# A change to a kernel

A Trainium2 kernel in Tile for eight cores. Each change is traced through the code before it is run; then its result is given, and at the end why.

## The inputs

From the reference program:

~~~python
kernel_name = 'mk_adaln_ffn_d1_seqx_r8_f404a4'
~~~

The reference program's inputs, by name, type and shape, before any split over the cores:

~~~text
x: bfloat16 [128, 32, 512]
cond_128: bfloat16 [128, 128]
fside_S_0: bfloat16 [32]
L0_cond_weight: bfloat16 [32, 8, 9]
L0_cond_c_weight: bfloat16 [32, 128]
L0_ffn_w_gate: bfloat16 [1376, 512]
L0_ffn_w_up: bfloat16 [1376, 512]
L0_ffn_w_down: bfloat16 [512, 1376]
~~~

## The kernel

This version passes the check below.

~~~python
import concourse.bass as bass
import concourse.tile as tile
from concourse import mybir
from concourse.libnrt import PhysicalAddress, get_dma_mask_from_physical
from concourse.replica_groups import logical_to_physical_core_id
BF = mybir.dt.bfloat16
F16 = mybir.dt.float16
F32 = mybir.dt.float32
ALU = mybir.AluOpType
ACTF = mybir.ActivationFunctionType
ET = mybir.EngineType
X = mybir.AxisListType.X
MAGIC = 1536.0
NT = 4
H = 512
INTER = 1376
PADI = 1408
CH = 43
CW = 8 * CH
KT = 11
KA = 6
CORES = ("core_a", "core_b", "hbm")
def input_shard_spec():
    return {
        "x": (CORES, None, None),
        "cond_128": (CORES, None),
        "L0_ffn_w_gate": (CORES, None),
        "L0_ffn_w_up": (CORES, None),
        "L0_ffn_w_down": (CORES, None),
    }
WAVES = [(0, 0, 512), (1, 0, 512), (2, 0, 256), (2, 256, 512), (3, 0, 256), (3, 256, 512)]
def kernel(tc, ins, outs):
    nc = tc.nc
    x, cond, fside = ins["x"], ins["cond_128"], ins["fside_S_0"]
    cw, ccw = ins["L0_cond_weight"], ins["L0_cond_c_weight"]
    wg, wu, wd = ins["L0_ffn_w_gate"], ins["L0_ffn_w_up"], ins["L0_ffn_w_down"]
    V, S, P, T = nc.vector, nc.scalar, nc.gpsimd, nc.tensor
    ov = outs[0][:, :, :].rearrange("(r t j) c l -> t (j c) r l", r=8, t=NT)
    with (
        tc.sbuf_pool(name="sb", bufs=1) as sb,
        tc.sbuf_pool(name="work", bufs=2) as wk,
        tc.psum_pool(name="ps", bufs=2) as ps,
    ):
        wl = [sb.tile([128, 8, 2 * 4 * CH], BF, name=f"wl{c}") for c in range(4)]
        wdl = sb.tile([128, 8, KT * 64], BF, name="wdl")
        rx = [sb.tile([128, 8, hi - lo], BF, name=f"rx{i}") for i, (_, lo, hi) in enumerate(WAVES)]
        with (
            tc.collective(
                replica_groups=[list(range(8))],
                shared_outs=[*[w[:] for w in wl], wdl[:], *[r[:] for r in rx]],
                sems=7 + len(WAVES),
            ) as cc,
            tc.manual_schedule(engines={ET.PE, ET.DVE, ET.Activation, ET.SP, ET.Pool}),
        ):
            wraw = sb.tile([86, 4, H], BF, name="wraw")
            x3 = sb.tile([96, 16, 520], BF, name="x3")
            wdraw = sb.tile([64, INTER], BF, name="wdraw")
            xt = sb.tile([128, NT, H], BF, name="xt")
            cwr = sb.tile([32, 8, 9], BF, name="cwr")
            condr = sb.tile([16, 128], BF, name="condr")
            ccr = sb.tile([32, 128], BF, name="ccr")
            biasw = sb.tile([128, 32], BF, name="biasw")
            def load_w(eng, w, a, gu):
                eng.dma_start(wraw[:, 2 * gu + a, :], w[86 * a : 86 * a + 86, :])
            def load_x(eng, t, n0, n1):
                eng.dma_start(
                    x3[32 * t : 32 * t + 32, n0:n1, 4 - t : 516 - t],
                    x[n0:n1, :, :].rearrange("n c l -> c n l"),
                )
            idf = sb.tile([128, 128], F32, name="idf")
            gmask = sb.tile([32, 4], F32, name="gmask")
            dummy = sb.tile([128, 1], F32, name="dummy")
            ones = sb.tile([128, 4], BF, name="ones")
            idb = sb.tile([128, 128], BF, name="idb")
            idh = sb.tile([128, 128], F16, name="idh")
            zer = sb.tile([128, H], BF, name="zer")
            V.memset(zer[:], 0.0)
            for t in range(3):
                rows = slice(32 * t, 32 * t + 32)
                V.memset(x3[rows, :, 0 : 4 - t], 0.0)
                V.memset(x3[rows, :, 516 - t : 520], 0.0)
            V.memset(dummy[:], 0.0)
            V.memset(biasw[:], 0.0)
            V.memset(ones[:], 1.0)
            load_w(nc.sync, wg, 0, 0)
            load_w(nc.scalar, wu, 0, 1)
            nc.scalar.dma_start(cwr[:], cw[:, :, :])
            load_x(nc.sync, 0, 0, 4)
            load_x(nc.sync, 1, 0, 4)
            S.activation(dummy[:], dummy[:], ACTF.Silu)
            load_x(nc.sync, 2, 0, 4)
            P.memset(gmask[:], 1.0)
            P.memset(idf[:], 0.0)
            P.affine_select(
                out=gmask[:], in_=gmask[:], compare_op=ALU.is_ge, fill=0.0, base=0,
                pattern=[[-8, 4]], channel_multiplier=1,
            )
            P.affine_select(
                out=idf[:], in_=idf[:], compare_op=ALU.not_equal, fill=1.0, base=0,
                pattern=[[-1, 128]], channel_multiplier=1,
            )
            P.affine_select(
                out=gmask[:], in_=gmask[:], compare_op=ALU.is_ge, fill=0.0, base=7,
                pattern=[[8, 4]], channel_multiplier=-1,
            )
            nc.gpsimd.dma_start(condr[:], cond[:, :])
            nc.gpsimd.dma_start(ccr[:], ccw[:, :])
            nc.gpsimd.dma_start(biasw[0:1, :], fside[:].rearrange("(a c) -> a c", a=1))
            for n0, n1 in ((4, 8), (8, 16)):
                for t in range(3):
                    load_x(nc.sync, t, n0, n1)
            load_w(nc.sync, wg, 1, 0)
            load_w(nc.sync, wu, 1, 1)
            V.tensor_copy(idb[:], idf[:])
            V.tensor_copy(idh[:], idf[:])
            wam = sb.tile([86, 2, 2], F32, name="wam")
            wsc = sb.tile([86, 2, 2], F32, name="wsc")
            winv = sb.tile([86, 2, 2], F32, name="winv")
            wq16 = sb.tile([86, 4, H], F16, name="wq16")
            wq = sb.tile([86, 4, H], BF, name="wq")
            mine = sb.tile([128, 4, 2, 4, CH], BF, name="mine")
            def w_max(p, gu):
                V.tensor_reduce(
                    wam[:, p, gu : gu + 1], wraw[:, 2 * gu + p, :], axis=X, op=ALU.max, apply_absolute_value=True
                )
            def w_scale(p):
                V.tensor_scalar(wsc[:, p, :], wam[:, p, :], 1.0 / 127.0, 1e-8, op0=ALU.mult, op1=ALU.max)
                V.reciprocal(winv[:, p, :], wsc[:, p, :])
            def w_round(p, gu, eng):
                a = 2 * gu + p
                if eng is S:
                    S.activation(wq16[:, a, :], wraw[:, a, :], ACTF.Copy, bias=MAGIC, scale=winv[:, p, gu : gu + 1])
                else:
                    eng.tensor_scalar(
                        wq16[:, a, :], wraw[:, a, :], winv[:, p, gu : gu + 1], MAGIC, op0=ALU.mult, op1=ALU.add
                    )
            def w_dequant(p, gu, eng):
                a = 2 * gu + p
                eng.tensor_scalar(
                    wq[:, a, :], wq16[:, a, :], -MAGIC, wsc[:, p, gu : gu + 1], op0=ALU.add, op1=ALU.mult
                )
            def w_transpose(p, gu, copy):
                a = 2 * gu + p
                pw = ps.tile([128, 4, 86], BF, tag="tp", name="pw")
                for k in range(4):
                    T.transpose(pw[:, k, :], wq[:, a, 128 * k : 128 * k + 128], idb[0:86, 0:86])
                src = pw[:].rearrange("p k (hf j) -> p hf k j", hf=2)
                copy(mine[:, 2 * p : 2 * p + 2, gu, :, :], src)
            def w_send(p):
                for c in (2 * p, 2 * p + 1):
                    cc.remote_dma_broadcast_einops(
                        wl[c][:], mine[:, c].rearrange("p g k j -> p (g k j)"),
                        remote_sem=cc.sems[c], local_sem=cc.sems[6], repeat="R p f -> S p R f",
                    )
                    cc.wait_inc(cc.sems[c], 16, acquire=[wl[c][:]])
            def keep_warm(n):
                warm = ps.tile([128, H], F32, tag="u", name="warm")
                for _ in range(n):
                    T.matmul(warm[:], zer[:, 0:128], zer[:], start=True, stop=True)
            w3 = sb.tile([96, 3, 32], BF, name="w3")
            wexp = sb.tile([32, 9, 4, 8], BF, name="wexp")
            ctT = sb.tile([128, 48], BF, name="ctT")
            ctx = sb.tile([128, NT], F32, name="ctx")
            def conv_weights():
                V.tensor_tensor(
                    wexp[:],
                    cwr[:].rearrange("o c t -> o t c").unsqueeze(2).broadcast_to([32, 9, 4, 8]),
                    gmask[:].unsqueeze(1).unsqueeze(3).broadcast_to([32, 9, 4, 8]),
                    op=ALU.mult,
                )
                p3 = ps.tile([96, 3, 32], BF, tag="dn", name="p3")
                for m in range(3):
                    T.transpose(
                        p3[:, m, :], wexp[:, 3 * m : 3 * m + 3].rearrange("o t g c -> o (t g c)"), idb[0:32, 0:32]
                    )
                S.copy(w3[:], p3[:])
            pcs = []
            def context_t():
                pc = ps.tile([128, 48], BF, tag="tp", name="pc")
                T.transpose(pc[:, 0:16], condr[:], idb[0:16, 0:16])
                T.transpose(pc[:, 16:48], ccr[:], idb[0:32, 0:32])
                pcs.append(pc)
            def context():
                S.copy(ctT[:], pcs[0][:])
                pctx = ps.tile([128, NT], F32, tag="u", name="pctx")
                cview = ctT[:, 0:16].rearrange("d (t j) -> d j t", j=4)
                for j in range(4):
                    T.matmul(pctx[32 * j : 32 * j + 32, :], ctT[:, 16:48], cview[:, j, :], start=True, stop=False)
                    T.matmul(pctx[32 * j : 32 * j + 32, :], biasw[:], ones[:], start=False, stop=True)
                S.copy(ctx[:], pctx[:])
            xam = sb.tile([128, NT], F32, name="xam")
            sx = sb.tile([128, NT], F32, name="sx")
            epsx = sb.tile([128, NT], F32, name="epsx")
            xinv = sb.tile([128, NT], F32, name="xinv")
            xqT = [sb.tile([128, 4, 128], BF, name=f"xqT{t}") for t in range(NT)]
            xq = [sb.tile([128, H], F16, name=f"xq{t}") for t in range(NT)]
            xc = [sb.tile([128, H], F32, name=f"xc{t}") for t in range(NT)]
            pcvs, pxs = {}, {}
            def conv(t):
                pcv = ps.tile([128, H], F32, tag=("dn", "g")[t // 2], name="pcv")
                pcvs[t] = pcv
                for m in range(3):
                    for j in range(4):
                        T.matmul(
                            pcv[32 * j : 32 * j + 32, :], w3[:, m, :], x3[:, 4 * t + j, 3 * m : 3 * m + 512],
                            start=(m == 0), stop=(m == 2),
                        )
            def x_bias(t):
                S.activation(xc[t][:], pcvs[t][:], ACTF.Identity, bias=ctx[:, t : t + 1])
            def x_max(t):
                V.tensor_reduce(xam[:, t : t + 1], xc[t][:], axis=X, op=ALU.max, apply_absolute_value=True)
            def x_scale(t):
                c1 = slice(t, t + 1)
                V.tensor_scalar(sx[:, c1], xam[:, c1], 1.0 / 127.0, 1e-8, op0=ALU.mult, op1=ALU.max)
            def x_recip(t):
                V.reciprocal(xinv[:, t : t + 1], sx[:, t : t + 1])
            def x_round(t, eng):
                eng.tensor_scalar(xq[t][:], xc[t][:], xinv[:, t : t + 1], MAGIC, op0=ALU.mult, op1=ALU.add)
            def x_transpose(t):
                px = ps.tile([128, 4, 128], F16, tag="tp", name="px")
                for k in range(4):
                    T.transpose(px[:, k, :], xq[t][:, 128 * k : 128 * k + 128], idh[:])
                pxs[t] = px
            def x_evac(t):
                S.activation(xqT[t][:], pxs[t][:], ACTF.Copy, bias=-MAGIC)
            dam = sb.tile([64, 1], F32, name="dam")
            dsc = sb.tile([64, 1], F32, name="dsc")
            dinv = sb.tile([64, 1], F32, name="dinv")
            dq16 = sb.tile([64, INTER], F16, name="dq16")
            dq = sb.tile([64, PADI], BF, name="dq")
            dmine = sb.tile([128, KT, 64], BF, name="dmine")
            def d_max():
                V.tensor_reduce(dam[:], wdraw[:], axis=X, op=ALU.max, apply_absolute_value=True)
            def d_scale():
                V.tensor_scalar(dsc[:], dam[:], 1.0 / 127.0, 1e-8, op0=ALU.mult, op1=ALU.max)
                V.reciprocal(dinv[:], dsc[:])
            def d_quant():
                P.tensor_scalar(dq16[:], wdraw[:], dinv[:], MAGIC, op0=ALU.mult, op1=ALU.add)
                P.tensor_scalar(
                    dq[:, 0:INTER].rearrange("p (c r j) -> p c r j", c=4, r=8),
                    dq16[:].rearrange("p (r c j) -> p c r j", c=4, r=8),
                    -MAGIC, dsc[:], op0=ALU.add, op1=ALU.mult,
                )
            def d_send():
                pd = ps.tile([128, KT, 64], BF, tag="dn", name="pd")
                for k in range(KT):
                    T.transpose(pd[:, k, :], dq[:, 128 * k : 128 * k + 128], idb[0:64, 0:64])
                S.copy(dmine[:], pd[:])
                cc.remote_dma_broadcast_einops(
                    wdl[:], dmine[:].rearrange("p k o -> p (k o)"), remote_sem=cc.sems[4], local_sem=cc.sems[6], repeat="R p f -> S p R f"
                )
                cc.wait_inc(cc.sems[4], 16, acquire=[wdl[:]])
            h = [sb.tile([128, PADI], F32, name=f"h{t}") for t in range(NT)]
            ham = sb.tile([128, NT, 4], F32, name="ham")
            pus, sgs = {}, {}
            def gu_g(c, t):
                wv = wl[c][:].rearrange("p r (g k j) -> p g k r j", g=2, k=4)
                pg = ps.tile([128, CW], F32, tag="g", name="pg")
                for k in range(4):
                    T.matmul(pg[:], xqT[t][:, k, :], wv[:, 0, k], start=(k == 0), stop=(k == 3))
                sg = wk.tile([128, CW], F32, name="sg")
                sgs[c, t] = (pg, sg)
            def gu_silu(c, t):
                pg, sg = sgs[c, t]
                S.activation(sg[:], pg[:], ACTF.Silu, scale=sx[:, t : t + 1])
            def gu_u(c, t):
                wv = wl[c][:].rearrange("p r (g k j) -> p g k r j", g=2, k=4)
                pu = ps.tile([128, CW], F32, tag="u", name="pu")
                for k in range(4):
                    T.matmul(pu[:], xqT[t][:, k, :], wv[:, 1, k], start=(k == 0), stop=(k == 3))
                pus[c, t] = pu
            def gu_mm(c, t):
                gu_g(c, t)
                gu_silu(c, t)
                gu_u(c, t)
            def gu_mul(c, t):
                V.tensor_tensor(h[t][:, CW * c : CW * c + CW], pus[c, t][:], sgs[c, t][1][:], op=ALU.mult)
            def gu_max(c, t):
                V.tensor_reduce(
                    ham[:, t, c : c + 1], h[t][:, CW * c : CW * c + CW], axis=X, op=ALU.max, apply_absolute_value=True
                )
            def gu(c, t):
                gu_mm(c, t)
                gu_mul(c, t)
                gu_max(c, t)
            hm = sb.tile([128, NT], F32, name="hm")
            hpre = sb.tile([128, NT], F32, name="hpre")
            hs = sb.tile([128, NT], F32, name="hs")
            hsc = sb.tile([128, NT], F32, name="hsc")
            hinv = sb.tile([128, NT], F32, name="hinv")
            hq = [wk.tile([128, PADI], F16, name="hq") for t in range(NT)]
            hT = [wk.tile([128, KT, 128], BF, name="hT") for t in range(NT)]
            def h_pre(t):
                c1 = slice(t, t + 1)
                V.tensor_reduce(hm[:, c1], ham[:, t, 0:3], axis=X, op=ALU.max)
                V.tensor_scalar(hpre[:, c1], hm[:, c1], 1.0 / 127.0, epsx[:, c1], op0=ALU.mult, op1=ALU.max)
            def h_scale(t):
                c1 = slice(t, t + 1)
                V.tensor_scalar(hs[:, c1], ham[:, t, 3:4], 1.0 / 127.0, hpre[:, c1], op0=ALU.mult, op1=ALU.max)
                V.reciprocal(hinv[:, c1], hs[:, c1])
            Q1, Q2 = 768, PADI
            def h_round(t):
                c1 = slice(t, t + 1)
                S.activation(hq[t][:, Q1:Q2], h[t][:, Q1:Q2], ACTF.Copy, bias=MAGIC, scale=hinv[:, c1])
                V.tensor_scalar(hq[t][:, 0:Q1], h[t][:, 0:Q1], hinv[:, c1], MAGIC, op0=ALU.mult, op1=ALU.add)
                V.tensor_tensor(hsc[:, c1], hs[:, c1], sx[:, c1], op=ALU.mult)
            pts = {}
            def h_transpose(t):
                tags = ("tp", "tp")
                for i, (lo, hi) in enumerate(((0, KA), (KA, KT))):
                    pt = ps.tile([128, KA, 128], F16, tag=tags[i], name="pt")
                    for k in range(lo, hi):
                        T.transpose(pt[:, k - lo, :], hq[t][:, 128 * k : 128 * k + 128], idh[:])
                    pts[t, i] = pt
            def h_evac_a(t):
                V.tensor_scalar(hT[t][:, 0:KA, :], pts[t, 0][:], MAGIC, 127.0, op0=ALU.subtract, op1=ALU.min)
            def h_evac_b(t):
                S.activation(hT[t][:, KA:KT, :], pts[t, 1][:, 0 : KT - KA, :], ACTF.Copy, bias=-MAGIC)
            dv = wdl[:].rearrange("p r (k o) -> p k r o", k=KT)
            dns = {}
            def down_mm(w, lo, hi):
                t, base, end = WAVES[w]
                if lo == base:
                    dns[w] = ps.tile([128, end - base], F32, tag="dn", name="dn")
                for k in range(KT):
                    T.matmul(
                        dns[w][:, lo - base : hi - base], hT[t][:, k, :], dv[:, k, lo // 64 : hi // 64, :],
                        start=(k == 0), stop=(k == KT - 1),
                    )
            def down(w):
                t, lo, hi = WAVES[w]
                down_mm(w, lo, hi)
                down_out(w)
            def down_out(w):
                t, lo, hi = WAVES[w]
                dn = dns[w]
                V.scalar_tensor_tensor(
                    rx[w][:, 0, :], dn[:], hsc[:, t : t + 1], xt[:, t, lo:hi], op0=ALU.mult, op1=ALU.add
                )
            def gather(w):
                t, lo, hi = WAVES[w]
                sem, sent = cc.sems[7 + w], cc.sems[5]
                for arm in tc.SwitchCoreId([ET.Pool, ET.SP], n=128):
                    rank = arm.logical % 8
                    base = arm.logical - rank
                    if rank == 0:
                        total = 0
                        for r in range(1, 8):
                            ph = logical_to_physical_core_id(base + r)
                            total += get_dma_mask_from_physical(ph, int(arm)).bit_count()
                        cc.wait_inc(sem, total, acquire=[rx[w][:, 1:8, :]])
                        nc.sync.dma_start(ov[t][:, :, lo:hi], rx[w][:])
                    else:
                        ph = logical_to_physical_core_id(base)
                        dst = PhysicalAddress.from_phys(ph)
                        mask = get_dma_mask_from_physical(int(arm), ph)
                        cc.remote_dma(
                            rx[w][:, rank, :], rx[w][:, 0, :], remote_sem=sem, local_sem=sent,
                            pid=dst.pnc, routing_id=dst.rid, dma_engine_mask=mask,
                        )
                        if w == len(WAVES) - 1:
                            cc.wait_inc(sent, len(WAVES) * mask.bit_count(), block_collective=True)
            keep_warm(8)
            w_max(0, 0)
            w_max(0, 1)
            conv_weights()
            context_t()
            w_scale(0)
            w_round(0, 0, V)
            w_round(0, 1, V)
            w_dequant(0, 0, V)
            w_dequant(0, 1, V)
            conv(0)
            context()
            x_bias(0)
            w_transpose(0, 0, V.tensor_copy)
            w_transpose(0, 1, S.copy)
            w_send(0)
            nc.gpsimd.dma_start(wdraw[:], wd[:, :])
            conv(1)
            x_bias(1)
            x_max(0)
            x_scale(0)
            conv(2)
            x_bias(2)
            x_recip(0)
            x_round(0, V)
            conv(3)
            x_bias(3)
            x_max(1)
            x_transpose(0)
            x_evac(0)
            x_scale(1)
            x_recip(1)
            x_round(1, P)
            x_max(2)
            x_scale(2)
            x_recip(2)
            x_round(2, P)
            gu_g(0, 0)
            x_transpose(1)
            x_evac(1)
            gu_silu(0, 0)
            gu_u(0, 0)
            x_max(3)
            x_scale(3)
            x_recip(3)
            x_round(3, P)
            w_max(1, 0)
            w_max(1, 1)
            w_scale(1)
            w_round(1, 0, P)
            w_round(1, 1, P)
            w_dequant(1, 0, P)
            w_dequant(1, 1, P)
            gu_mul(0, 0)
            gu_g(0, 1)
            x_transpose(2)
            x_evac(2)
            gu_silu(0, 1)
            gu_u(0, 1)
            gu_max(0, 0)
            gu_mul(0, 1)
            gu_g(0, 2)
            x_transpose(3)
            x_evac(3)
            gu_silu(0, 2)
            gu_u(0, 2)
            gu_max(0, 1)
            gu_mul(0, 2)
            gu_max(0, 2)
            gu(0, 3)
            w_transpose(1, 0, V.tensor_copy)
            w_transpose(1, 1, V.tensor_copy)
            w_send(1)
            d_max()
            d_scale()
            d_quant()
            V.tensor_scalar(epsx[:], xinv[:], 1e-8, None, op0=ALU.mult)
            V.memset(dq[:, INTER:PADI], 0.0)
            for t in range(NT):
                P.memset(h[t][:, INTER:PADI], 0.0)
            gu(1, 0)
            gu(1, 1)
            gu(1, 2)
            gu(1, 3)
            d_send()
            gu(2, 0)
            nc.gpsimd.dma_start(xt[:], x[:, :, :].rearrange("(t j) c l -> (j c) t l", t=NT))
            gu_mm(3, 0)
            h_pre(0)
            gu_mul(3, 0)
            gu_max(3, 0)
            gu_mm(2, 1)
            h_scale(0)
            h_round(0)
            gu_mul(2, 1)
            gu_max(2, 1)
            gu_mm(3, 1)
            h_pre(1)
            gu_mul(3, 1)
            gu_max(3, 1)
            h_transpose(0)
            gu_mm(2, 2)
            h_scale(1)
            h_evac_a(0)
            h_evac_b(0)
            h_round(1)
            gu_mul(2, 2)
            gu_max(2, 2)
            down(0)
            cc.wait_inc(cc.sems[6], 5 * nc.gpsimd.remote_dma_broadcast_local_sem_inc, block_collective=True)
            gather(0)
            gu_mm(3, 2)
            h_pre(2)
            gu_mul(3, 2)
            gu_max(3, 2)
            h_transpose(1)
            gu_mm(2, 3)
            h_evac_a(1)
            h_evac_b(1)
            h_scale(2)
            h_round(2)
            gu_mul(2, 3)
            gu_max(2, 3)
            down(1)
            gather(1)
            h_transpose(2)
            gu_mm(3, 3)
            h_evac_a(2)
            h_evac_b(2)
            h_pre(3)
            gu_mul(3, 3)
            gu_max(3, 3)
            h_scale(3)
            h_round(3)
            down(2)
            gather(2)
            down_mm(3, 256, 384)
            h_transpose(3)
            h_evac_a(3)
            h_evac_b(3)
            down_mm(3, 384, 512)
            down_out(3)
            gather(3)
            down(4)
            gather(4)
            down(5)
            gather(5)
~~~

## The check

Each version is built for the chip and then run in the instruction-level simulator with its race detector on. The run must end, and the outputs must be finite and agree with the reference within bounds. A version can fail by a data race, a semaphore race, a deadlock, NaN or inf, wrong values, a read of memory that it has not written, or a refusal by the build. The simulator fills memory that was never written with NaN and refuses most reads of bytes that still belong to an earlier tile. Tile gives a tile its slot at its first write; tiles of one tag take their slots in the order in which the code first writes them, while other ready work may be reordered; a deadlock over slots is found when the kernel is built.

## Change 1, to the kernel above

~~~diff
--- before.py
+++ after.py
@@ -109,8 +109,6 @@
             for n0, n1 in ((4, 8), (8, 16)):
                 for t in range(3):
                     load_x(nc.sync, t, n0, n1)
-            load_w(nc.sync, wg, 1, 0)
-            load_w(nc.sync, wu, 1, 1)
             V.tensor_copy(idb[:], idf[:])
             V.tensor_copy(idh[:], idf[:])
             wam = sb.tile([86, 2, 2], F32, name="wam")
@@ -119,10 +117,15 @@
             wq16 = sb.tile([86, 4, H], F16, name="wq16")
             wq = sb.tile([86, 4, H], BF, name="wq")
             mine = sb.tile([128, 4, 2, 4, CH], BF, name="mine")
-            def w_max(p, gu):
-                V.tensor_reduce(
+            def w_max(p, gu, eng=V):
+                eng.tensor_reduce(
                     wam[:, p, gu : gu + 1], wraw[:, 2 * gu + p, :], axis=X, op=ALU.max, apply_absolute_value=True
                 )
+            wf = sb.tile([86, 2, 256], BF, name="wf")
+            def w_fold(p):
+                P.tensor_tensor(wf[:], wraw[:, p:4:2, 0:256], wraw[:, p:4:2, 256:512], op=ALU.abs_max)
+            def w_max2(p):
+                V.tensor_reduce(wam[:, p, :], wf[:], axis=X, op=ALU.max)
             def w_scale(p):
                 V.tensor_scalar(wsc[:, p, :], wam[:, p, :], 1.0 / 127.0, 1e-8, op0=ALU.mult, op1=ALU.max)
                 V.reciprocal(winv[:, p, :], wsc[:, p, :])
@@ -139,15 +142,20 @@
                 eng.tensor_scalar(
                     wq[:, a, :], wq16[:, a, :], -MAGIC, wsc[:, p, gu : gu + 1], op0=ALU.add, op1=ALU.mult
                 )
-            def w_transpose(p, gu, copy):
+            pws = {}
+            def w_transpose(p, gu):
                 a = 2 * gu + p
                 pw = ps.tile([128, 4, 86], BF, tag="tp", name="pw")
                 for k in range(4):
                     T.transpose(pw[:, k, :], wq[:, a, 128 * k : 128 * k + 128], idb[0:86, 0:86])
-                src = pw[:].rearrange("p k (hf j) -> p hf k j", hf=2)
+                pws[p, gu] = pw
+            def w_evac(p, gu, hf, copy):
+                copy(mine[:, 2 * p + hf, gu, :, :], pws[p, gu][:, :, CH * hf : CH * hf + CH])
+            def w_evac2(p, gu, copy):
+                src = pws[p, gu][:].rearrange("p k (hf j) -> p hf k j", hf=2)
                 copy(mine[:, 2 * p : 2 * p + 2, gu, :, :], src)
-            def w_send(p):
-                for c in (2 * p, 2 * p + 1):
+            def w_send(*cs):
+                for c in cs:
                     cc.remote_dma_broadcast_einops(
                         wl[c][:], mine[:, c].rearrange("p g k j -> p (g k j)"),
                         remote_sem=cc.sems[c], local_sem=cc.sems[6], repeat="R p f -> S p R f",
@@ -162,7 +170,7 @@
             ctT = sb.tile([128, 48], BF, name="ctT")
             ctx = sb.tile([128, NT], F32, name="ctx")
             def conv_weights():
-                V.tensor_tensor(
+                P.tensor_tensor(
                     wexp[:],
                     cwr[:].rearrange("o c t -> o t c").unsqueeze(2).broadcast_to([32, 9, 4, 8]),
                     gmask[:].unsqueeze(1).unsqueeze(3).broadcast_to([32, 9, 4, 8]),
@@ -180,8 +188,9 @@
                 T.transpose(pc[:, 0:16], condr[:], idb[0:16, 0:16])
                 T.transpose(pc[:, 16:48], ccr[:], idb[0:32, 0:32])
                 pcs.append(pc)
+            def context_evac():
+                S.copy(ctT[:], pcs[0][:])
             def context():
-                S.copy(ctT[:], pcs[0][:])
                 pctx = ps.tile([128, NT], F32, tag="u", name="pctx")
                 cview = ctT[:, 0:16].rearrange("d (t j) -> d j t", j=4)
                 for j in range(4):
@@ -195,27 +204,42 @@
             xqT = [sb.tile([128, 4, 128], BF, name=f"xqT{t}") for t in range(NT)]
             xq = [sb.tile([128, H], F16, name=f"xq{t}") for t in range(NT)]
             xc = [sb.tile([128, H], F32, name=f"xc{t}") for t in range(NT)]
-            pcvs, pxs = {}, {}
-            def conv(t):
-                pcv = ps.tile([128, H], F32, tag=("dn", "g")[t // 2], name="pcv")
-                pcvs[t] = pcv
-                for m in range(3):
+            pcvs, pxs, xs = {}, {}, {}
+            def conv(t, lo=0, hi=3, more=False):
+                if lo == 0:
+                    pcvs[t] = ps.tile([128, H], F32, tag=("dn", "g")[t // 2], name="pcv")
+                pcv = pcvs[t]
+                for m in range(lo, hi):
                     for j in range(4):
                         T.matmul(
                             pcv[32 * j : 32 * j + 32, :], w3[:, m, :], x3[:, 4 * t + j, 3 * m : 3 * m + 512],
-                            start=(m == 0), stop=(m == 2),
+                            start=(m == 0), stop=(m == 2 and not more),
                         )
+            def conv_context(t):
+                for j in range(4):
+                    n = 4 * t + j
+                    T.matmul(
+                        pcvs[t][32 * j : 32 * j + 32, :], ctT[:, 16:48], ctT[:, n : n + 1].broadcast_to([128, H]),
+                        start=False, stop=False,
+                    )
+                for j in range(4):
+                    T.matmul(
+                        pcvs[t][32 * j : 32 * j + 32, :], biasw[:], ones[:, 0:1].broadcast_to([128, H]),
+                        start=False, stop=True,
+                    )
+                xs[t] = pcvs[t]
             def x_bias(t):
+                xs[t] = xc[t]
                 S.activation(xc[t][:], pcvs[t][:], ACTF.Identity, bias=ctx[:, t : t + 1])
             def x_max(t):
-                V.tensor_reduce(xam[:, t : t + 1], xc[t][:], axis=X, op=ALU.max, apply_absolute_value=True)
+                V.tensor_reduce(xam[:, t : t + 1], xs[t][:], axis=X, op=ALU.max, apply_absolute_value=True)
             def x_scale(t):
                 c1 = slice(t, t + 1)
                 V.tensor_scalar(sx[:, c1], xam[:, c1], 1.0 / 127.0, 1e-8, op0=ALU.mult, op1=ALU.max)
             def x_recip(t):
                 V.reciprocal(xinv[:, t : t + 1], sx[:, t : t + 1])
             def x_round(t, eng):
-                eng.tensor_scalar(xq[t][:], xc[t][:], xinv[:, t : t + 1], MAGIC, op0=ALU.mult, op1=ALU.add)
+                eng.tensor_scalar(xq[t][:], xs[t][:], xinv[:, t : t + 1], MAGIC, op0=ALU.mult, op1=ALU.add)
             def x_transpose(t):
                 px = ps.tile([128, 4, 128], F16, tag="tp", name="px")
                 for k in range(4):
@@ -229,8 +253,12 @@
             dq16 = sb.tile([64, INTER], F16, name="dq16")
             dq = sb.tile([64, PADI], BF, name="dq")
             dmine = sb.tile([128, KT, 64], BF, name="dmine")
+            df = sb.tile([64, 688], BF, name="df")
+            def d_fold():
+                P.tensor_tensor(df[:], wdraw[:, 0:688], wdraw[:, 688:1376], op=ALU.abs_max)
+                P.tensor_tensor(df[:, 0:344], df[:, 0:344], df[:, 344:688], op=ALU.max)
             def d_max():
-                V.tensor_reduce(dam[:], wdraw[:], axis=X, op=ALU.max, apply_absolute_value=True)
+                V.tensor_reduce(dam[:], df[:, 0:344], axis=X, op=ALU.max)
             def d_scale():
                 V.tensor_scalar(dsc[:], dam[:], 1.0 / 127.0, 1e-8, op0=ALU.mult, op1=ALU.max)
                 V.reciprocal(dinv[:], dsc[:])
@@ -365,54 +393,58 @@
             w_max(0, 1)
             conv_weights()
             context_t()
+            context_evac()
             w_scale(0)
             w_round(0, 0, V)
             w_round(0, 1, V)
             w_dequant(0, 0, V)
             w_dequant(0, 1, V)
-            conv(0)
+            conv(0, 0, 1, True)
+            w_transpose(0, 0)
+            w_evac(0, 0, 0, V.tensor_copy)
+            conv(0, 1, 3, True)
+            w_transpose(0, 1)
+            w_evac(0, 1, 0, V.tensor_copy)
+            w_send(0)
+            V.memset(wraw[:, 1:4:2, 0:2], 0.0)
+            load_w(nc.sync, wg, 1, 0)
+            load_w(nc.sync, wu, 1, 1)
+            conv_context(0)
             context()
-            x_bias(0)
-            w_transpose(0, 0, V.tensor_copy)
-            w_transpose(0, 1, S.copy)
-            w_send(0)
+            conv(1)
+            x_max(0)
+            w_evac(0, 0, 1, V.tensor_copy)
+            x_bias(1)
+            x_scale(0)
+            w_evac(0, 1, 1, V.tensor_copy)
+            w_send(1)
             nc.gpsimd.dma_start(wdraw[:], wd[:, :])
-            conv(1)
-            x_bias(1)
-            x_max(0)
-            x_scale(0)
             conv(2)
             x_bias(2)
             x_recip(0)
             x_round(0, V)
             conv(3)
-            x_bias(3)
             x_max(1)
             x_transpose(0)
             x_evac(0)
+            x_bias(3)
             x_scale(1)
             x_recip(1)
-            x_round(1, P)
+            x_round(1, V)
             x_max(2)
             x_scale(2)
+            gu_g(0, 0)
+            x_max(3)
             x_recip(2)
             x_round(2, P)
-            gu_g(0, 0)
+            x_scale(3)
+            w_fold(1)
+            x_recip(3)
+            x_round(3, P)
             x_transpose(1)
             x_evac(1)
             gu_silu(0, 0)
             gu_u(0, 0)
-            x_max(3)
-            x_scale(3)
-            x_recip(3)
-            x_round(3, P)
-            w_max(1, 0)
-            w_max(1, 1)
-            w_scale(1)
-            w_round(1, 0, P)
-            w_round(1, 1, P)
-            w_dequant(1, 0, P)
-            w_dequant(1, 1, P)
             gu_mul(0, 0)
             gu_g(0, 1)
             x_transpose(2)
@@ -420,7 +452,13 @@
             gu_silu(0, 1)
             gu_u(0, 1)
             gu_max(0, 0)
+            w_max2(1)
+            w_scale(1)
             gu_mul(0, 1)
+            w_round(1, 0, S)
+            w_round(1, 1, S)
+            w_dequant(1, 0, P)
+            w_dequant(1, 1, P)
             gu_g(0, 2)
             x_transpose(3)
             x_evac(3)
@@ -428,24 +466,39 @@
             gu_u(0, 2)
             gu_max(0, 1)
             gu_mul(0, 2)
+            d_fold()
+            gu_mm(0, 3)
+            w_transpose(1, 0)
+            w_transpose(1, 1)
+            w_evac2(1, 0, V.tensor_copy)
+            w_evac2(1, 1, S.copy)
+            w_send(2, 3)
             gu_max(0, 2)
-            gu(0, 3)
-            w_transpose(1, 0, V.tensor_copy)
-            w_transpose(1, 1, V.tensor_copy)
-            w_send(1)
+            gu_mul(0, 3)
             d_max()
             d_scale()
             d_quant()
-            V.tensor_scalar(epsx[:], xinv[:], 1e-8, None, op0=ALU.mult)
             V.memset(dq[:, INTER:PADI], 0.0)
             for t in range(NT):
                 P.memset(h[t][:, INTER:PADI], 0.0)
-            gu(1, 0)
-            gu(1, 1)
-            gu(1, 2)
-            gu(1, 3)
+            gu_mm(1, 0)
+            gu_max(0, 3)
+            gu_mul(1, 0)
+            gu_mm(1, 1)
+            gu_max(1, 0)
+            gu_mul(1, 1)
+            V.tensor_scalar(epsx[:], xinv[:], 1e-8, None, op0=ALU.mult)
+            gu_mm(1, 2)
+            gu_max(1, 1)
+            gu_mul(1, 2)
+            gu_mm(1, 3)
             d_send()
-            gu(2, 0)
+            gu_max(1, 2)
+            gu_mul(1, 3)
+            gu_mm(2, 0)
+            gu_max(1, 3)
+            gu_mul(2, 0)
+            gu_max(2, 0)
             nc.gpsimd.dma_start(xt[:], x[:, :, :].rearrange("(t j) c l -> (j c) t l", t=NT))
             gu_mm(3, 0)
             h_pre(0)
~~~

### Trace

**Step 1. The hunks in order.**
- The two `load_w(nc.sync, w*, 1, ·)` leave the early SP stream.
- `w_max` gains an `eng` argument. `wf` [86,2,256] BF, `w_fold` (Pool) and `w_max2` (V) are new.
- `w_transpose` keeps its PSUM tile in `pws` (tag "tp"). `w_evac` copies one half and `w_evac2` both. `w_send` takes chunk numbers and uses `sems[c]` and `sems[6]`.
- `conv_weights` moves its multiply to Pool.
- `context_evac` is split from `context`.
- `conv` takes a range of m. `conv_context` adds the context into `pcvs[t]` by matmul. `xs[t]` is either PSUM or `xc[t]`.
- `df` [64,688] BF and `d_fold` are new, and `d_max` reads `df`.
- The call order changes up to `gu_max(2, 0)`. A memset of `wraw[:, 1:4:2, 0:2]` precedes the late loads.

**Step 2. Late weight loads.** Does the memset destroy weights? `1:4:2` names a = 1 and 3. `load_w(nc.sync, wg, 1, 0)` writes a = 2·0+1 = 1, and the `wu` load writes a = 3. Each covers all 512 columns of 86 rows, so both zeros per row are overwritten. The DMA is a later write of the same bytes, so Tile orders it behind the memset, and `w_fold(1)`, traced later, orders behind the DMAs. Earlier reads of `wraw` touch only a = 0 and 2. Nothing is left unwritten.

**Step 3. The folds.** `wraw[:, p:4:2, 0:256]` with p = 1 gives a = 1, 3, that is gu = 0, 1, in the order of `wam[:, 1, :]`. The result is max(|lo|,|hi|), exact in BF because it selects values; the plain max then suffices since `wf` is nonnegative. `d_fold` reduces 1376 to 688, then 0:344 against 344:688. `d_max` reads 0:344, all of which is written. The in-place output coincides exactly with `in0`.

Both Pool instructions cover the same 64 partitions, so each Q7 core reads only what it wrote itself. Operands are in SBUF. Whether `abs_max` is accepted on Pool is something the Trainium skill does not say; this stays a residual risk.

**Step 4. `conv_weights` on Pool.** Operands are `cwr`, `gmask` and `wexp`, all SBUF, with three free dims. `gmask` comes from Pool's own affine_selects on the same 32 partitions, and `cwr` comes by DMA, tracked. The Trainium skill bars Pool from PSUM, and none is touched here.

**Step 5. Accumulation in `pcvs[0]`.** Could a start flag or a transpose clear the bits midway? `conv(0, 0, 1, True)` issues four start=True matmuls, j = 0..3, on quadrants 32j. By the Trainium skill's PSUM page a first matmul clears the bank only over the quadrants it writes, so these are independent. Then `pw` for (0,0) is written in a "tp" bank, a different bank; likewise for (0,1). m = 1 and 2 follow with start=False, and m = 2 has stop False because `more` is set. `conv_context(0)` adds four matmuls with stop=False, then four with stop=True. All write 512 columns, and every bit has been set by m = 0. The sum is conv + context + bias.

Indices: t = 0, j = 3 uses column 3 of `ctT`, and the former `cview[:, j, t]` was column 4t+j, the same. lhsT [128,32] and rhs [128,512] with step 0 yield [32,512]. `ctT` is written by `context_evac()` before this, `biasw` by memset and DMA, and `ones` by memset. `xs[0]` is thus set before `x_max(0)`.

**Step 6. Readers of `xs`.** `x_max(0)` and `x_round(0, V)` read PSUM on V, with one PSUM tensor each; legal. `x_round(1, V)` reads `xc[1]`. `x_round(2, P)` and `x_round(3, P)` read `xc`, in SBUF, because `x_bias` sets `xs[t] = xc[t]` for 1 to 3 before their `x_max`. `x_bias(3)` now follows `x_evac(0)` but precedes `x_max(3)`. No Pool read of PSUM results.

**Step 7. Chunk halves.** Chunk 0 needs `mine[:, 0, 0]` and `mine[:, 0, 1]`: `w_evac(0,0,0)` and `w_evac(0,1,0)` precede `w_send(0)`. Chunk 1 needs hf = 1: both copies precede `w_send(1)`. The source slice is [128,4,43], the same as the target. It starts 86 bytes in, a multiple of 2, which is all a PSUM read requires. `w_send(2, 3)` follows both `w_evac2`. Four sends plus `d_send` make 5, matching the `5 *` wait on `sems[6]`; `sems[0..3]` each get one send and one wait.

**Step 8. PSUM slots.** Two per tag.
- "tp": pc 0, pw00 1, pw01 0, px0 1, px1 0, px2 1, px3 0, pw10 1, pw11 0. pw01 waits for `context_evac`, an S copy that depends only on PE work already issued. px0 waits for `w_evac(0,0,1)`, on V ahead of `x_round(0)`, which px0 needs anyway. px1 waits for `w_evac(0,1,1)`, also earlier on V.
- "dn": p3 0, pcv0 1, pcv1 0, pd 1. pd waits for `x_round(0)`, long past.
- "g": pcv2 0, pcv3 1, pg00 0, pg01 1. pg00 needs `x_bias(2)`, pg01 needs `x_bias(3)`; both precede `gu_silu(0,0)` on S.
- "u": warm 0, pctx 1, pu00 0, pu01 1, pu02 0 after `gu_mul(0,0)`, pu03 1 after `gu_mul(0,1)`.

**Step 9. A cycle among queues?** Second weight half: P `w_fold(1)` waits on the SP loads; V `w_max2`, `w_scale(1)`; S `w_round(1, ·)`, after `gu_silu(0,1)`; P `w_dequant`, after `x_round(3)`; PE `w_transpose(1, ·)`, after `gu_mm(0,3)`; V and S copies; P `w_send(2,3)`. `gu_mm(0,3)` needs `gu_mul(0,1)`, on V before the copies. `d_fold` is on P ahead of `w_send(2,3)`, so V's `d_max` does not wait on the sends, and `d_quant` comes behind them. Each edge points backwards in program order. Should Pool itself hold a remote wait, every core sends that chunk before waiting on it.

**Step 10. The rotated `gu` part.** "sg" has two slots: silu(1,2) needs `gu_mul(1,0)`, listed before `gu_mm(1,2)`; silu(1,3) needs `gu_mul(1,1)`, listed before it; silu(2,0) needs `gu_mul(1,2)`, listed before `d_send`. Every (0,3), (1,0..3), (2,0) has one mul and then one max, so `ham` is full. `epsx` comes after all four `x_recip` and before `h_pre(0)`. `w_round(1, ·, S)` has Copy with immediate bias and an SBUF pointer scale, legal on ScalarE.

**Step 11. Weighing.** No fault survives. New SBUF is 1024 + 1376 bytes per partition, small. The riskiest access is the PSUM accumulation of `conv_context(0)`, closed by `start=(m == 0)`, which sets all its columns' bits, and by the transposes being in other banks. The remaining doubt is `ALU.abs_max` on Pool, which would end in a build refusal. The forecast is a pass.

Verdict before the run: it passes the check (chance of passing: 82 in 100).

### Result

The version was refused by the build.

~~~text
AssertionError: tensor_tensor on nc.gpsimd: abs_max with in0 dt.bfloat16, in1 dt.bfloat16 and out dt.bfloat16 has no Pool-engine datapath: with a floating-point out the Pool engine runs only pow, or add, subtract and mult on floating-point inputs (neuron-cc: NCC_IBIR766 "the Pool engine only supports pow/add/subtract/mult for float TensorTensor", or NCC_IXCG966 / NCC_IXCG083 when in0 is a 32- or 64-bit integer); use nc.vector.tensor_tensor
~~~

## Trying a fix

Steps 3 and 11 left `abs_max` on Pool as a doubt, and the build decides it. The message names a Pool `tensor_tensor` with both inputs and the output in bfloat16, and allows only pow, add, subtract and mult there. The first traced match is `w_fold(1)`, whose `P.tensor_tensor` reads two halves of BF `wraw` and writes BF `wf`. Both lines of `d_fold` have the same slip: `abs_max` on `wdraw`, then `max` on `df`, also outside the allowed list. A repair needs an engine that takes these operations. The message names `nc.vector`, so all three lines move to `V`, which keeps the folds and the shorter reductions. The Pool multiply in `conv_weights` is allowed and stays.

~~~diff
--- before.py
+++ after.py
@@ -124,5 +124,5 @@
             wf = sb.tile([86, 2, 256], BF, name="wf")
             def w_fold(p):
-                P.tensor_tensor(wf[:], wraw[:, p:4:2, 0:256], wraw[:, p:4:2, 256:512], op=ALU.abs_max)
+                V.tensor_tensor(wf[:], wraw[:, p:4:2, 0:256], wraw[:, p:4:2, 256:512], op=ALU.abs_max)
             def w_max2(p):
                 V.tensor_reduce(wam[:, p, :], wf[:], axis=X, op=ALU.max)
@@ -256,6 +256,6 @@
             df = sb.tile([64, 688], BF, name="df")
             def d_fold():
-                P.tensor_tensor(df[:], wdraw[:, 0:688], wdraw[:, 688:1376], op=ALU.abs_max)
-                P.tensor_tensor(df[:, 0:344], df[:, 0:344], df[:, 344:688], op=ALU.max)
+                V.tensor_tensor(df[:], wdraw[:, 0:688], wdraw[:, 688:1376], op=ALU.abs_max)
+                V.tensor_tensor(df[:, 0:344], df[:, 0:344], df[:, 344:688], op=ALU.max)
             def d_max():
                 V.tensor_reduce(dam[:], df[:, 0:344], axis=X, op=ALU.max)
~~~

No maximum remains on Pool, and every fold has its two inputs at partition 0 in SBUF. `V` now waits for the late `wraw` loads, which need only its earlier memset, and for `wdraw`, whose DMA follows sends fed by earlier copies; no cycle forms. No tile or semaphore count changes. The remaining risks are the exact meaning of `abs_max` on two tensors and a fault that the early refusal hid, such as the context matmuls with a broadcast operand. A pass is likely. Chance of passing: 82 in 100.

The patched version stopped with an error in the simulator.

~~~text
concourse.bass_interp.WorkerFailure: Worker process crashed during simulation: 1 (exit code 1), 2 (exit code 1), 3 (exit code 1), 4 (exit code 1), 5 (exit code 1), 6 (exit code 1), 7 (exit code 1), 8 (exit code 1)
Worker 1 raised NotImplementedError: DVE TensorTensor wait:S[DMAHW4_88]>=32 out=[dt.bfloat16@wf_175_set:[[512, 86], [1, 512]]] in=[dt.bfloat16@wraw_119_set+512:[[2048, 86], [1024, 2], [1, 256]], dt.bfloat16@wraw_119_set+768:[[2048, 86], [1024, 2], [1, 256]]] op=AluOpType.abs_max  update:S[DVE_88]++1 layer=timed_kernel: abs_max has no VectorE implementation on trn2 (neuron-cc rejects it); use GpSimd
(The other workers' errors are in this exception's `raised`, and on stderr.)
~~~

### A second try, on top of the first

The first try cured the Pool refusal, since the build now completes, but its choice of engine was wrong: the new message says that `abs_max` has no VectorE implementation on trn2. It names `w_fold(1)`: `wf` as output, and `wraw` at offsets +512 and +768, which are a = 1 at columns 0 and 256, with step 1024 to a = 3. Its advice of GpSimd meets the earlier refusal for bfloat16. So neither engine runs this fold, and the first line of `d_fold` would fail alike. A repair can take the absolute maximum from an operation the kernel already runs. `tensor_reduce` with `apply_absolute_value=True` serves: `w_max2` reads both gates of `wraw` in one instruction, `d_max` reads `wdraw`, and both folds go.

~~~diff
--- before.py
+++ after.py
@@ -122,9 +122,8 @@
                     wam[:, p, gu : gu + 1], wraw[:, 2 * gu + p, :], axis=X, op=ALU.max, apply_absolute_value=True
                 )
-            wf = sb.tile([86, 2, 256], BF, name="wf")
-            def w_fold(p):
-                V.tensor_tensor(wf[:], wraw[:, p:4:2, 0:256], wraw[:, p:4:2, 256:512], op=ALU.abs_max)
             def w_max2(p):
-                V.tensor_reduce(wam[:, p, :], wf[:], axis=X, op=ALU.max)
+                V.tensor_reduce(
+                    wam[:, p, :], wraw[:, p:4:2, :], axis=X, op=ALU.max, apply_absolute_value=True
+                )
             def w_scale(p):
                 V.tensor_scalar(wsc[:, p, :], wam[:, p, :], 1.0 / 127.0, 1e-8, op0=ALU.mult, op1=ALU.max)
@@ -254,10 +253,6 @@
             dq = sb.tile([64, PADI], BF, name="dq")
             dmine = sb.tile([128, KT, 64], BF, name="dmine")
-            df = sb.tile([64, 688], BF, name="df")
-            def d_fold():
-                V.tensor_tensor(df[:], wdraw[:, 0:688], wdraw[:, 688:1376], op=ALU.abs_max)
-                V.tensor_tensor(df[:, 0:344], df[:, 0:344], df[:, 344:688], op=ALU.max)
             def d_max():
-                V.tensor_reduce(dam[:], df[:, 0:344], axis=X, op=ALU.max)
+                V.tensor_reduce(dam[:], wdraw[:], axis=X, op=ALU.max, apply_absolute_value=True)
             def d_scale():
                 V.tensor_scalar(dsc[:], dam[:], 1.0 / 127.0, 1e-8, op0=ALU.mult, op1=ALU.max)
@@ -439,5 +434,4 @@
             x_round(2, P)
             x_scale(3)
-            w_fold(1)
             x_recip(3)
             x_round(3, P)
@@ -467,5 +461,4 @@
             gu_max(0, 1)
             gu_mul(0, 2)
-            d_fold()
             gu_mm(0, 3)
             w_transpose(1, 0)
~~~

No `abs_max` remains. `w_max2(1)` yields [86, 2] in gate order from a = 1 and 3, both fully loaded, and `d_max` is again the line that passed before the change. Two scratch tiles go, and no semaphore or PSUM slot changes. `V` waits for the late loads at `w_max2(1)`, which need only its earlier memset. The first eight-core run stopped at this fold, so later parts, the second sends and the rotated `gu` order, are untested; their traced order holds. Chance of passing: 86 in 100.

The patched version passed the check.

The run confirms that the patched version builds and agrees with the reference in the simulator; it was not run on a chip. The patch cures the fault: no two-tensor `abs_max` is left, and both maxima come from `V.tensor_reduce` with `apply_absolute_value=True`. It gives up the folds on Pool and the shorter reductions they fed, while the rest of change 1 stays. The second try says that `w_max2` reads both gates; the two slices are the gate weights (a = 1) and the up weights (a = 3).

## Why change 1 failed

Two rules decide the case, and both come from the tool messages, not from a skill page. With a floating-point output, Pool's `tensor_tensor` runs only pow, add, subtract and mult. On trn2, VectorE has no `abs_max` for `tensor_tensor` either. Each message points to the other engine, but for these `BF` operands neither runs the fold.

Before the change these lines were protected because every absolute maximum was a one-tensor `V.tensor_reduce`. The plain `ALU.max` in the second line of `d_fold` is outside Pool's list as well; the build stopped at `abs_max` before judging it there. In the first try the build let it through on `V`, but the simulator stopped before executing it.

On a chip. The build refuses this version, so no program exists and nothing reaches a chip.

The trace in hindsight. Step 3 went wrong. It checked the arithmetic, the partitions and the memory, then left whether `abs_max` is accepted on Pool as "a residual risk", and step 11 wrongly said that no fault survives and forecast a pass over that open question at 82. It passed over the plain `ALU.max` on Pool without any doubt.

The printed code gave a warning, though no proof: the kernel before the change issues no Pool `tensor_tensor` at all, its Pool arithmetic being `tensor_scalar`, and both folds bring ops found in no other `tensor_tensor` there. The same warning held for the first try, which moved `abs_max` to `V` on the first message's general advice. Step 4's multiply in `conv_weights` is on the permitted list and stays in the patched version.

To carry over. When a change puts a `tensor_tensor` on Pool, check the op together with its dtypes: with a floating-point output the build accepts only pow, or add, subtract and mult on floating-point inputs, so `max` and `abs_max` do not belong there. Before moving the op, check that the other engine implements it: on trn2 VectorE has no `tensor_tensor` `abs_max`, while its `tensor_reduce` with `op=ALU.max` and `apply_absolute_value=True` passes the check here.
